# A change to a kernel

A Trainium2 kernel in raw Bass. Each change is traced through the code before it is run; then its result is given, and at the end why.

## The inputs

The reference program's inputs, by name, type and shape:

~~~text
x: float32 [6250, 128]
src: int32 [206250]
dst: int32 [206250]
edge_type_9: int32 [206250]
L0_gnn_W: float32 [128, 128]
L0_gnn_b: float32 [128]
L1_gnn_W_msg: float32 [128, 128]
L1_gnn_b_msg: float32 [128]
L1_gnn_edge_embed: float32 [9, 128]
L1_gnn_W_ih: float32 [384, 128]
L1_gnn_W_hh: float32 [384, 128]
L1_gnn_b_ih: float32 [384]
L1_gnn_b_hh: float32 [384]
~~~

## The kernel

This version passes the check below. Parts that the changes do not touch are left out, as marked.

~~~python
import numpy as np
from contextlib import ExitStack, contextmanager
import concourse.bass as bass
from concourse import mybir
F32, F16, BF16, I32 = mybir.dt.float32, mybir.dt.float16, mybir.dt.bfloat16, mybir.dt.int32
ALU = mybir.AluOpType
ACT = mybir.ActivationFunctionType
AX = mybir.AxisListType.X
N, D, E, TYPES = 6250, 128, 206250, 9
LO = 125
BLOCKS = N // LO
EPS = 1e-5
P = slice(0, LO)
CB = 2
CH = CB * LO
CHUNKS = N // CH
WIN = 2
CHWIN = LO
EDGES_MAX = 128
EDGE = 3 * EDGES_MAX
TA, TB = 3, 3
SLOTS = BLOCKS + TB
WCOLS = WIN * SLOTS
CUTS = (0, 31, 62, 93, CHWIN)
BATCHES = len(CUTS) - 1
BATCH = max(b - a for a, b in zip(CUTS, CUTS[1:]))
QUOTA = 25
# ... lines 28 to 32 left out
RAW = 6
FRING = 6
PARTE = E // LO
HEADS, HLEN = 3125, 66
HPART = HEADS // LO
PAIRS = (CHUNKS + 1) // 2
PNODES = 2 * WIN
REACH = [HLEN + 64 * k for k in range(PNODES)]
# ... lines 41 to 43 left out
STEPS = [(0, 1), (1, 3), (3, 7), (7, 10), (10, PAIRS)]
MAXSTEP = 4
FIRSTHEADS = 13
# ... lines 47 to 52 stand in the diff
XB = BLOCKS // XP
TBATCHES = BLOCKS // TBATCH
# ... lines 55 to 58 left out
SIGNED = [(q, k) for q in range(PAIRS) for k in range(1, PNODES) if PNODES * q + k < BLOCKS]
# ... lines 60 to 75 left out
class Chain:
    def __init__(self, eng, sem):
        self.eng, self.sem, self.base, self.k = eng, sem, 0, 0
    def did(self, ins):
        ins.then_inc(self.sem, 1)
        self.k += 1
        return ins
    def wait(self, but=0):
        self.eng.wait_ge(self.sem, self.base + self.k - but)
    def wait_to(self, k):
        self.eng.wait_ge(self.sem, self.base + k)
    @contextmanager
    def loop(self, i, times, steps):
        before = self.base + self.k
        self.base, self.k = before + steps * i, 0
        yield
        assert self.k == steps, (self.k, steps)
        self.base, self.k = before + steps * times, 0
def over_tiles(eng, body, chain=None, steps=0):
# ... lines 95 to 101 left out
def positive(eng, sem, value):
    if not isinstance(value, int) or value > 0:
        eng.wait_ge(sem, value)
def spread(a, shape):
    return a.unsqueeze(2).broadcast_to(shape)
def gnn(nc, x, edges, dst, dst_heads, w0t, b0, wmt, bm, emb, wiht, whht, bih, bhh, out):
    ctx = ExitStack()
    sems = {name: ctx.enter_context(nc.semaphore(name)) for name in SEMAPHORES}
    def sem(name):
        return sems[name]
# ... lines 112 to 115 left out
    with ctx:
        adj_d = dram("adjacency", (CHUNKS, 128, BLOCKS * CH), F16)
        h1T_d = dram("h1_turned", (CHUNKS, 128, CH), F32)
# ... lines 119 to 121 left out
        x_sb = sb("x_sb", [128, BLOCKS, D], F32)
# ... lines 123 to 128 left out
        HOT = 128 + WCOLS
# ... lines 130 to 132 left out
        combo = hot[:, :, :, 128:HOT]
# ... lines 134 to 136 left out
        fields = sb("fields", [128, FRING, 5, EDGES_MAX], F16)
# ... lines 138 to 141 left out
        iota_w = sb("iota_w", [128, WCOLS], F16)
        iota_lo = sb("iota_lo", [128, 128], F16)
        iota_row = sb("iota_row", [128, LO + 1], F16)
        iota_t = sb("iota_t", [128, 1 + WIN, TB], F16)
        ident = sb("ident", [128, 128], F32)
        identh = sb("identh", [128, 128], F16)
        nidenth = sb("nidenth", [128, 128], F16)
        ones = sb("ones", [128, 128], F32)
        onesh = sb("onesh", [128, 1], F16)
        iota_s = sb("iota_s", [128, PAIRS + 1], F16)
        onesb = sb("onesb", [128, LO], BF16)
        b_parts = sb("b_parts", [128, CB, D], BF16)
# ... lines 154 to 185 left out
        least = sb("least", [128, 1], F32)
# ... lines 187 to 191 left out
        aggr = sb("aggr", [128, CH], F32)
        hst = sb("hst", [128, CH], F32)
# ... lines 194 to 222 left out
        tri, at = carve(early, at, 128)
# ... lines 224 to 226 left out
        raw_dst, at = carve(early.bitcast(I32), 0, PARTE + 1)
        unsorted = early[:, at:at + PARTE // 2].bitcast(F16)
        at += PARTE // 2
        h0 = tabs[1][:, :].bitcast(F32).rearrange("p (b f) -> p b f", f=D)
        rz, at = carve(early, at, 2, CH)
        msgs, at = carve(early, at, CH)
        nin, at = carve(early, at, CH)
# ... lines 234 to 239 stand in the diff
        counted_v = counted_n.rearrange("p (h n) -> p h n", n=CH)
        ps = ctx.enter_context(nc.psum_tensor("ps", [128, 8, 512], F32))
# ... lines 242 to 246 left out
        psRZ = [ps[:, 3 * a, 0:CH] for a in range(2)]
        psN = ps[:, 1, :].rearrange("p (a n) -> p a n", a=2)[:, :, 0:CH]
        psO = ps[P, 2, 0:CB * D].rearrange("p (b f) -> p b f", f=D)
# ... lines 250 to 255 left out
        out_v = out.rearrange("(p b) f -> p b f", p=LO)
# ... lines 257 to 264 left out
        rows_in, erows_in, diag, same, lower, sums, before = (cut(k, 128) for k in range(7))
# ... lines 266 to 295 left out
        def blocks(q):
            return slice(CB * q, CB * q + CB)
# ... lines 298 to 301 left out
        def chunk(m):
            return (CHUNKS - 2, CHUNKS - 1)[m] if m < 2 else m - 2
# ... lines 304 to 311 left out
        def sync_prepare(sp):
            sp.dma_start(heads_i[:, :], dst_heads).then_inc(sem("heads_in"), 16)
            for to, a in ((wm_sb[:, :], wmt), (bm_sb[:, :], bm.partition_broadcast(128)), (embs[:, :], emb),
                          (b0_sb[:, :], b0.partition_broadcast(128)), (bg_i[:, :], bih), (bg_h[:, :], bhh)):
                sp.dma_start(to, a).then_inc(sem("weights_in"), 16)
            sp.wait_ge(sem("ends_set"), 1)
# ... lines 318 to 325 left out
            sp.dma_start(w0_sb[:, :], w0t).then_inc(sem("later_in"), 16)
        def sync_build(sp):
            for c in range(CHUNKS):
                if c >= 2:
                    sp.wait_ge(sem("hst"), c - 1)
                    sp.dma_start(h1T_d[c - 2], hst[:, :]).then_inc(sem("h1T_out"), 16)
                sp.wait_ge(sem("evac"), UNITS * (c + 1))
                par = c % 2
                if c < CHUNKS - 2:
# ... lines 335 to 337 left out
                    sp.dma_start(adj_d[c, LO:128, 0:first], ring[LO:128, par, BLOCKS * CH:SLOTS * CH])\
                      .then_inc(sem(f"adj_out{par}"), 16)
# ... lines 340 to 369 stand in the diff
                q, s = chunk(m), slot(m)
                for j, (a, b) in enumerate(PARTS):
                    sp.wait_ge(sem("used1"), 4 * (m - 2) + j + 1)
# ... lines 373 to 410 stand in the diff
            gp.iota(iota_row[:, :], [[1, LO + 1]], base=KEY, channel_multiplier=0, allow_small_or_imprecise_dtypes=True)
            gp.iota(iota_w[:, :].rearrange("p (d n) -> p d n", d=WIN), [[BLOCKS, WIN], [1, SLOTS]], base=0,
                    channel_multiplier=0, allow_small_or_imprecise_dtypes=True)
            gp.iota(iota_t[:, 0, :], [[1, TA]], base=KEY, channel_multiplier=0, allow_small_or_imprecise_dtypes=True)
            gp.iota(iota_t[:, 1:1 + WIN, :], [[TB, WIN], [1, TB]], base=0, channel_multiplier=0,
                    allow_small_or_imprecise_dtypes=True).then_inc(sem("consts"), 1)
# ... lines 417 to 422 left out
            def run_edges(g):
                gp.wait_ge(sem("run_i"), step_of(g) + 1)
                positive(gp, sem("fields"), g - RAW + 1)
                gp.indirect_dma_start(raw[P, g % RAW, :], None, edges.rearrange("(a n) k -> a (n k)", a=1),
                                      bass.IndirectOffsetOnAxis(run_i[P, g:g + 1], 1)).then_inc(sem(f"runs_in{g % RAW}"), 16)
# ... lines 428 to 437 left out
        def search_heads(v, ch):
# ... lines 439 to 459 left out
            v.tensor_copy(totals[P, :], psCnt[:, PAIRS:PAIRS + 1].broadcast_to([LO, PAIRS])).then_inc(sem("totals"), 1)
            v.wait_ge(sem("counted"), 1)
            ch.did(v.tensor_scalar(row[P, :], psCnt[:, 0:PAIRS], -1.0, 0.0, ALU.add, ALU.max))
            ch.wait()
# ... lines 464 to 470 stand in the diff
            for j in range(JUNK):
                positive(v, sem(f"signs{j}"), len(range(j, signed, JUNK)))
        def search_runs(v, ch, m):
            a, b = STEPS[m]
            n, whole = b - a, min(b, BLOCKS // PNODES)
            v.wait_ge(sem(f"cand_in{m}"), 16 * n)
            ch.did(v.tensor_tensor(below[P, 0:n, :], cand[P, a:b, 0:HLEN], spread(thr[P, a:b], [LO, n, HLEN]), ALU.is_lt))
            ch.wait()
            ch.did(v.tensor_reduce(cnt[P, 0:n], below[P, 0:n, :], AX, ALU.add))
            ch.wait()
            firsts = starts[P, PNODES * a:BLOCKS:PNODES][:, 0:n]
            ch.did(v.tensor_tensor(firsts, row[P, a:b], cnt[P, 0:n], ALU.add))
            signed_waits(v, *max((q, k) for q, k in SIGNED if q < b))
            others = starts[P, PNODES * a:PNODES * whole].rearrange("p (q k) -> p q k", k=PNODES)[:, :, 1:PNODES]
            ch.did(v.scalar_tensor_tensor(others, node_sums[P, a:whole, :], 0.5, row_half[P, a:whole, :], ALU.mult, ALU.add))
            if whole < b:
                ch.did(v.scalar_tensor_tensor(starts[P, PNODES * whole + 1:BLOCKS].unsqueeze(1),
                                              node_sums[P, whole:b, 0:BLOCKS - PNODES * whole - 1], 0.5,
                                              row_half[P, whole:b, 0:BLOCKS - PNODES * whole - 1], ALU.mult, ALU.add))
            ch.wait()
            runs = slice(2 * a, min(2 * b, CHUNKS))
            v.tensor_scalar(run_i[P, runs], starts[P, 0:BLOCKS:WIN][:, runs], 3.0, None, ALU.mult).then_inc(sem("run_i"), 1)
        def unpack_steps(v, ch, g, n):
            at, to = slice(g % RAW, g % RAW + n), slice(g % FRING, g % FRING + n)
# ... lines 495 to 517 left out
            v.scalar_tensor_tensor(f_col, t_n, float(BLOCKS), e_src, ALU.mult, ALU.add).then_inc(sem("fields"), n)
# ... lines 519 to 521 left out
                pass
        def vector_prepare(v, ch):
# ... lines 524 to 535 stand in the diff
            ch.did(v.tensor_copy(b_parts[0:1, 0, :], b0_sb[0:1, :]))
            ch.did(v.tensor_copy(bias_high.bitcast(BF16)[:, 0:D], b0_sb[:, :]))
# ... lines 538 to 556 left out
        def row_stats(v, ch, k, a, b):
            v.wait_ge(sem(f"x_in{k}"), 32)
            for n in range(k * XB + a, k * XB + b):
                ch.did(v.bn_stats(xst[P, n, :], x_sb[P, n, :]))
        def join_stats(v, ch):
# ... lines 562 to 565 left out
            ch.wait(but=1)
            ch.did(v.scalar_tensor_tensor(xdif[P, :], xdif[P, :], D / 4.0, xdif[P, :], ALU.mult, ALU.mult))
            ch.did(v.tensor_scalar(nmean[P, :], xsum[P, :], -0.5, None, ALU.mult))
            ch.wait(but=1)
# ... lines 570 to 589 left out
        def check_sorted(v, ch):
            v.wait_ge(sem("dst_in"), 16)
            ch.did(v.tensor_tensor(unsorted[P, :], raw_dst[P, 1:PARTE + 1], raw_dst[P, 0:PARTE], ALU.is_lt))
            ch.wait()
            ch.did(v.tensor_reduce(flags[P, 1:2], unsorted[P, :], AX, ALU.max))
        def scale_rows(v, ch):
# ... lines 596 to 598 left out
            v.scalar_tensor_tensor(a0[P, :], deg[P, :], 1.0, a0[P, :], ALU.max, ALU.mult).then_inc(sem("a_square"), 1)
# ... lines 600 to 607 left out
            v.tensor_tensor(c0[P, :], nmean[P, :], a0[P, :], ALU.mult).then_inc(sem("scale0"), 1)
# ... lines 609 to 613 left out
        def low_rows(v, t):
            at = slice(TBATCH * t, TBATCH * t + TBATCH)
            v.wait_ge(sem("tab0_hi"), t + 1)
            v.scalar_tensor_tensor(tabv[0][P, at, 1, :], h0[P, at, :], 0.0, tabv[0][P, at, 0, :], ALU.max,
                                   ALU.subtract).then_inc(sem("tab0"), 1)
        def onehots(v, ch, c, b):
# ... lines 620 to 625 left out
            else:
                positive(v, sem("spent"), (BATCHES - 1) * before + k + 1)
            n = CUTS[b + 1] - CUTS[b]
            at = slice(CUTS[b], CUTS[b + 1])
            lo2, col2 = (mch[:, par, k, at, :] for k in range(2))
            even = LO + 1
            ch.did(v.tensor_tensor(
                lohot[:, s, 0:n, 0:even].rearrange("p k (a t) -> p k a t", t=2),
# ... lines 634 to 647 stand in the diff
                            iota_t[:, :, :].unsqueeze(1).broadcast_to([128, n, 1 + WIN, TB]),
                            mch_s[:, par, :, at, :].rearrange("p m k t -> p k m t"),
                            ALU.is_equal).then_inc(sem("onehot"), 1)
        def post0_x_vector(v, ch, k):
            v.wait_ge(sem("psX"), k + 1)
            v.tensor_tensor(x_sb[P, blocks(k), :], psX, x_sb[P, blocks(k), :], ALU.add).then_inc(sem("x1"), 1)
# ... lines 654 to 660 left out
        def post0_norm_vector(v, ch, k):
# ... lines 662 to 664 left out
            v.scalar_tensor_tensor(pnm[P, :], pmv[P, :, 0], -1.0, prs[P, :], ALU.mult, ALU.mult).then_inc(sem("pnm"), 1)
        def vector_build(v, ch):
            for c in range(CHUNKS):
# ... lines 668 to 670 left out
                for b in range(BATCHES):
                    onehots(v, ch, c, b)
                    if c >= 2 and (BATCHES * (c - 2) + b) % AHEAD == 0:
# ... lines 674 to 679 stand in the diff
                            search_runs(v, ch, 2)
                            unpack(v, ch, 1, 2)
                        if b == 2:
                            row_stats(v, ch, 4, 0, XB)
                            join_stats(v, ch)
                            search_runs(v, ch, 3)
                        if b == 3:
                            search_runs(v, ch, 4)
                            scale_rows(v, ch)
# ... lines 689 to 704 stand in the diff
        def add_counts(v, m, j):
            a, b = (CH * k for k in PARTS[j])
# ... lines 707 to 716 left out
        def post1_gate_vector(v, ch, m):
            v.wait_ge(sem("psN"), m + 1)
            v.wait_ge(sem("r"), m + 1)
            positive(v, sem("nn"), m)
            ch.did(v.scalar_tensor_tensor(nin, psN[:, 1, :], bg_h[:, 2:3], rz[:, 0, :], ALU.add, ALU.mult))
            ch.wait()
            v.tensor_tensor(nin, nin, psN[:, 0, :], ALU.add).then_inc(sem("nin"), 1)
        def post1_state_vector(v, ch, m):
            v.wait_ge(sem("z"), m + 1)
            v.wait_ge(sem("nn"), m + 1)
            positive(v, sem("psO"), m)
            ch.did(v.tensor_tensor(hnew, h1c[:, m % 2, :], nn, ALU.subtract))
            ch.wait()
# ... lines 730 to 735 stand in the diff
            v.tensor_tensor(x_sb[P, blocks(q), :], psO, x_sb[P, blocks(q), :], ALU.add).then_inc(sem("result"), 1)
        def fold_counts(v, ch, to, other):
            ch.did(v.tensor_tensor(counted_v[P, :, 0:to], counted_v[P, :, 0:to], counted_v[P, :, other:other + to],
# ... lines 739 to 750 left out
        def vector_layer1(v, ch):
            last = CHUNKS - 1
            v.wait_ge(sem("built"), UNITS * CHUNKS)
            add_counts(v, 0, 0)
            post0_x_vector(v, ch, last)
# ... lines 756 to 762 stand in the diff
                parts = [divmod(i, 4) for i in range(counted, to)]
                counted = to
                add_counts(v, *parts[0])
                add_counts(v, *parts[1])
                post1_gate_vector(v, ch, m - 1)
                add_counts(v, *parts[2])
# ... lines 769 to 774 stand in the diff
            fold_counts(v, ch, 124, 126)
            fold_counts(v, ch, 62, 64)
            post1_gate_vector(v, ch, last - 1)
            fold_counts(v, ch, 32, 32)
            post1_state_vector(v, ch, last - 1)
            compare_degrees(v, ch)
            post1_out_vector(v, last - 1)
# ... lines 782 to 788 stand in the diff
            for k in range(1, PNODES):
                if (q, k) not in SIGNED:
                    continue
                made, j = divmod(SIGNED.index((q, k)), JUNK)
                positive(act, sem(f"signs{j}"), made)
                act.activation(signs[P, j, 0:REACH[k]], cand[P, q, 0:REACH[k]], ACT.Sign, bias=thr_sign[P, q, k:k + 1],
                               scale=-2.0, accum_out=node_sums[P, q, k - 1:k]).then_inc(sem(f"signs{j}"), 1)
        def row_keys(act, g, n):
            at, to = slice(g % RAW, g % RAW + n), slice(g % FRING, g % FRING + n)
# ... lines 798 to 802 left out
        def turn_scalar_steps(act, g):
            par = g % 2
            act.wait_ge(sem("turned"), g + 1)
            positive(act, sem("onehot"), BATCHES * (g - 1))
# ... lines 807 to 809 left out
            act.activation(mch[:, par, 1, :, :], spread(psTurn[:, 1, :], [128, CHWIN, 2]), ACT.Copy,
                           bias=-float(place * WIN * BLOCKS)).then_inc(sem("mch_keys"), 1)
# ... lines 812 to 824 left out
        def evacuate(act, c, u):
# ... lines 826 to 829 left out
            to = lambda k, banks, m: adj[c % 2][:, :, k:k + banks * m].rearrange("p h (b x) -> p h b x", b=banks)
# ... lines 831 to 852 left out
        def post0_aggr_scalar(act, k):
            act.wait_ge(sem("used0"), k + 1)
            positive(act, sem("psX"), k)
            act.activation(by_block(aggr[:, :]), by_node(psD[k % 2]), ACT.Relu, scale=1.0 / HSCALE)\
               .then_inc(sem("aggr"), 1)
# ... lines 858 to 867 left out
        def post0_h1_half(act, k, j):
            ins = act.activation(h1s[P, j, :], x_sb[P, CB * k + j, :], ACT.Relu, bias=pnm[P, j:j + 1],
                                 scale=prs[P, j:j + 1])
            if j == CB - 1:
                ins.then_inc(sem("h1"), 1)
# ... lines 873 to 879 stand in the diff
            if k == 0:
                act.wait_ge(sem("tab0"), BLOCKS // TBATCH)
            act.activation(tabv[1][P, blocks(k), 0, :], psM, ACT.Copy).then_inc(sem("tab_hi"), 1)
        def post0_low_scalar(act, k):
            act.wait_ge(sem("psF"), k + 1)
            act.activation(tabv[1][P, blocks(k), 1, :], psM, ACT.Copy).then_inc(sem("tab_lo"), 1)
# ... lines 886 to 895 left out
        def scalar_main(act):
# ... lines 897 to 906 stand in the diff
            turn_scalar(act, 0)
            search_signs(act, 3)
# ... lines 909 to 952 left out
        def post1_message_scalar(act, m):
            act.wait_ge(sem("used1"), 4 * m + 4)
            positive(act, sem("psZ"), m)
            act.activation(by_block(msgs), by_node(psD[(CHUNKS + m) % 2]), ACT.Copy, scale=ginv[:, 0:1])\
               .then_inc(sem("msg"), 1)
        def post1_gate_scalar(act, m):
            act.wait_ge(sem("psR"), m + 1)
            positive(act, sem("hnew"), m)
            act.activation(rz[:, 0, :], psRZ[0], ACT.Sigmoid, bias=bg[:, 0:1]).then_inc(sem("r"), 1)
            act.wait_ge(sem("psZ"), m + 1)
            act.activation(rz[:, 1, :], psRZ[1], ACT.Sigmoid, bias=bg[:, 1:2]).then_inc(sem("z"), 1)
            act.wait_ge(sem("nin"), m + 1)
            act.activation(nn, nin, ACT.Tanh, bias=bg_i[:, 2:3]).then_inc(sem("nn"), 1)
        def scalar_layer1(act):
            post0_scalar(act, CHUNKS - 1)
# ... lines 968 to 981 stand in the diff
            pe.wait_ge(sem("squares"), 1)
# ... lines 983 to 988 stand in the diff
            positive(pe, sem("mch"), g)
            for k, f in enumerate((F_LO, F_COL, F_TA)):
                pe.matmul(psTurn[:, k, :], fields[P, g % FRING, f, :], identh[P, P], start=True, stop=True)
            pe.matmul(psTurn[:, 3, :], fields[P, g % FRING, F_NODE, :], ident3[P, P], start=True, stop=False)
            pe.matmul(psTurn[:, 3, :], fields[P, g % FRING, F_TA, :], nident3[P, P], start=False, stop=False)
            pe.matmul(psTurn[:, 3, :], fields[P, g % FRING, F_TYPE, :], identh[P, P], start=False, stop=True)\
              .then_inc(sem("turned"), 1)
        def build_window(pe, c, w):
# ... lines 997 to 999 left out
            if k == 0:
                pe.wait_ge(sem("onehot"), BATCHES * c + b + 1)
# ... lines 1002 to 1010 left out
        def product0(pe, c, first, last):
            for i in range(first, last):
                h, s = divmod(i, 2)
                mm = pe.matmul(psD[c % 2], tabv[0][P, h, s, :], adj[c % 2][P, h, :], start=i == 0,
                               stop=i == 2 * BLOCKS - 1)
                if i == 2 * BLOCKS - 1:
                    mm.then_inc(sem("used0"), 1)
        def post0_x_tensor(pe, k):
            pe.wait_ge(sem("aggr"), k + 1)
            positive(pe, sem("tab_lo"), k)
            if k == 0:
                pe.wait_ge(sem("later_in"), 16)
# ... lines 1023 to 1033 left out
        def post0_table_tensor(pe, k):
            pe.wait_ge(sem("hst"), k + 1)
# ... lines 1036 to 1044 left out
        SENT = [0, 14, 38, 60, 80, 100]
        def tensor_build(pe):
            for c in range(CHUNKS):
                sent = 0
                for w in range(CHWIN):
                    build_window(pe, c, w)
                    if c == 0 and w == CUTS[2]:
                        pe.wait_ge(sem("gsc_set"), 1)
                        pe.matmul(psG, gsc[0:1, :], ones[0:1, 0:1], start=True, stop=True).then_inc(sem("g_col"), 1)
                    if c == 0 and w == 3 * QUOTA:
                        turn_tensor(pe, 1)
# ... lines 1056 to 1065 stand in the diff
                            positive(pe, sem("aggr"), c - 2)
                        b, k = divmod(w, QUOTA)
                        to = (SENT[1] * (k - 11) // (QUOTA - 12) if b == 0 else
                              SENT[b] + (SENT[b + 1] - SENT[b]) * (k + 1) // QUOTA)
                        product0(pe, c - 1, sent, to)
                        sent = to
# ... lines 1072 to 1078 stand in the diff
            pe.wait_ge(sem("aggr"), CHUNKS - 2)
            steps = (post0_x_tensor, post0_turn_tensor, post0_table_tensor, post0_low_tensor)
            for a, b, post in zip((0, 16, 50, 60, 70), (16, 50, 60, 70, 100), steps + (None,)):
# ... lines 1082 to 1104 stand in the diff
            for j in range(CB):
                last = pe.transpose(psO[:, j, :], hnew[:, LO * j:LO * (j + 1)], ident[:, :])
            last.then_inc(sem("psO"), 1)
        LAST0 = {8: post0_x_tensor, 26: post0_turn_tensor, 31: post0_table_tensor, 36: post0_low_tensor}
        def tensor_layer1(pe):
# ... lines 1110 to 1112 left out
            for m in range(CHUNKS):
                bank = (CHUNKS + m) % 2
                if m:
                    positive(pe, sem("msg"), m - 1)
                else:
                    pe.wait_ge(sem("aggr"), CHUNKS - 1)
                for j, (a, b) in enumerate(PARTS):
                    if m >= 2:
                        pe.wait_ge(sem(f"load{slot(m)}_{j}"), 16 * (m // 2))
                    for h in range(a, b):
# ... lines 1123 to 1129 left out
                            last.then_inc(sem("used1"), 1)
                        if m == 0 and h in LAST0:
# ... lines 1132 to 1140 stand in the diff
        def general_sync(sp):
            sp.dma_start(flat_e[P, :], edges[0:E, :].rearrange("(p n) k -> p (n k)", p=LO)).then_inc(sem("Gflat_in"), 16)
            sp.dma_start(x_sb[P, :, :], x_v).then_inc(sem("Gx_in"), 16)
            sp.wait_ge(sem("Gtab_zero"), 1)
            zero = tabs[0][:, :].bitcast(F32)[P, 0:(N + LO) // LO * D // 3]
            for k in range(2):
                rows = sum_d[k].rearrange("(p r) f -> p (r f)", p=LO)
# ... lines 1148 to 1153 left out
            def sums_in(L, n):
                positive(sp, sem(f"Gturned{L}"), n)
                sp.dma_start(sum_in[P, :, :], sum_v[L][:, blocks(n), :]).then_inc(sem(f"Gsum_in{L}"), 16)
            sp.wait_ge(sem("Gadded0"), 16 * PARTE)
            for n in range(CHUNKS):
                sums_in(0, n)
                sp.wait_ge(sem("Gtbs"), n + 1)
                sp.dma_start(table_v[:, blocks(n), :], Gtbs[P, :, :]).then_inc(sem("Gtable1_out"), 16)
            sp.wait_ge(sem("Gadded1"), 16 * PARTE)
            for n in range(CHUNKS):
                sums_in(1, n)
                sp.wait_ge(sem("Gresult"), n + 1)
                sp.dma_start(out_v[:, blocks(n), :], x_sb[P, blocks(n), :]).then_inc(sem("Gout"), 16)
# ... lines 1167 to 1203 left out
        def general_gpsimd(gp):
# ... lines 1205 to 1208 left out
            gp.affine_select(out=before[:, :], in_=before[:, :], compare_op=ALU.is_gt, fill=0.0, base=0,
                             pattern=[[-1, 128]], channel_multiplier=1)
            gp.iota(trash_c, [[1, 1]], base=N, channel_multiplier=1,
                    allow_small_or_imprecise_dtypes=True).then_inc(sem("Gconst"), 1)
            gp.wait_ge(sem("Gsum_zero"), 96)
            gp.wait_ge(sem("Gemb_out"), 16)
            for L in range(2):
# ... lines 1216 to 1219 left out
                def tile(t):
                    gp.wait_ge(sem("Gindex"), t + 1 + PARTE * L)
                    gp.sem_inc(sem("Gconst"), 1)
                    gp.indirect_dma_start(rows_in[0:NE, :], None, table_d,
                                          bass.IndirectOffsetOnAxis(isrc[0:NE, :], 0)).then_inc(sem(f"Grows{L}"), 16)
                    if L:
                        gp.indirect_dma_start(erows_in[0:NE, :], None, emb_d,
                                              bass.IndirectOffsetOnAxis(itype[0:NE, :], 0)).then_inc(sem("Gerows"), 16)
                    gp.wait_ge(sem("Gsums"), t + 1 + PARTE * L)
# ... lines 1229 to 1302 left out
        def general_post0_vector(v, ch, n):
# ... lines 1304 to 1322 left out
            v.scalar_tensor_tensor(pnm[P, :], pmv[P, :, 0], -0.5, prs[P, :], ALU.mult, ALU.mult).then_inc(sem("Gpnm"), 1)
# ... lines 1324 to 1327 left out
        def general_post1_vector(v, ch, n):
# ... lines 1329 to 1343 left out
            v.tensor_tensor(x_sb[P, blocks(n), :], GpsM, x_sb[P, blocks(n), :], ALU.add).then_inc(sem("Gresult"), 1)
        def general_tensor(pe):
# ... lines 1346 to 1355 left out
            for L in range(2):
                def tile(t):
                    pe.wait_ge(sem("Gdiag"), t + 1 + PARTE * L)
                    pe.matmul(GpsA[0:NE, 0:NE], ones[0:NE, 0:NE], diag[0:NE, 0:NE], start=True, stop=True)\
                      .then_inc(sem("Gacross"), 1)
                    pe.wait_ge(sem("Gsame"), t + 1 + PARTE * L)
# ... lines 1362 to 1395 left out
        def general_post1_tensor(pe, n):
# ... lines 1397 to 1407 left out
            pe.matmul(GpsN[:, 1, :], whh_sb[:, w], h, start=True, stop=True).then_inc(sem("GpsN"), 1)
            pe.wait_ge(sem("Ghnew"), n + 1)
            positive(pe, sem("Gresult"), n)
            for j in range(CB):
                last = pe.transpose(GpsM[:, j, :], Ghnew[:, LO * j:LO * (j + 1)], ident[:, :])
            last.then_inc(sem("GpsO"), 1)
        block = ctx.enter_context(nc.Block())
        def branch(eng, general):
# ... lines 1416 to 1422 stand in the diff
            sync_prepare(sp)
# ... lines 1424 to 1430 stand in the diff
            scalar_layer1(act)
# ... lines 1432 to 1438 left out
            ch = Chain(v, sem("v_chain"))
# ... lines 1440 to 1470 left out
~~~

## The check

Each version is built for the chip and then run in the instruction-level simulator with its race detector on. The run must end, and the outputs must be finite and agree with the reference within bounds. A version can fail by a data race, a semaphore race, a deadlock, NaN or inf, wrong values, a read of memory that it has not written, or a refusal by the build. The simulator fills memory that was never written with NaN and refuses most reads of bytes that still belong to an earlier tile.

## Change 1, to the kernel above

~~~diff
--- before.py
+++ after.py
@@ -47,6 +47,7 @@
 MAGIC = 12582912.0
 KEY = 1025
 HSCALE = 4096.0
+ORDER_AT = 2
 PARTS = [(0, 13), (13, 26), (26, 38), (38, BLOCKS)]
 TBATCH = 10
 XP = 5
@@ -234,6 +235,7 @@
         nn, at = carve(early, at, CH)
         hnew, at = carve(early, at, CH)
         h1c, at = carve(early, at, 2, CH)
+        old_part, new_share = hst[:, :], aggr[:, :]
         words = raw[:, :, :].rearrange("p g n -> p (g n)").bitcast(F32)
         wih_sb, whh_sb = words[:, 0:3 * D], words[:, 3 * D:6 * D]
         counted_n = work[:, 0:BLOCKS * CH // 2].bitcast(F16)
@@ -340,30 +342,31 @@
                 else:
                     sp.dma_start(ring[LO:128, par, 0:TB * CH], ring[LO:128, par, BLOCKS * CH:SLOTS * CH])\
                       .then_inc(sem("types_moved"), 16)
+                if c == CHUNKS - 2:
+                    sp.wait_ge(sem("fields"), CHUNKS)
+                    for to, a in ((wih_sb, wiht), (whh_sb, whht)):
+                        sp.dma_start(to, a).then_inc(sem("later_in"), 16)
             sp.wait_ge(sem("scaled"), 1)
             for k in range(TA):
                 sp.dma_start(tabv[1][LO + k:LO + k + 1, 0:TB, :, :], embh[TB * k:TB * (k + 1), :, :])\
                   .then_inc(sem("emb_in"), 16)
-            for k in range(CHUNKS - 2, CHUNKS):
-                sp.wait_ge(sem("hst"), k + 1)
-                sp.dma_start(h1T_d[k], hst[:, :]).then_inc(sem("h1T_out"), 16)
+            sp.wait_ge(sem("used0"), CHUNKS)
+            for m in range(2):
+                sp.wait_ge(sem("hst"), chunk(m) + 1)
+                sp.dma_start(h1c[:, m, :], hst[:, :]).then_inc(sem(f"h1c_in{m}"), 16)
         def sync_h1(sp, m):
-            sp.wait_ge(sem("h1T_out"), 16 * CHUNKS)
+            sp.wait_ge(sem("h1T_out"), 16 * (CHUNKS - 2))
             positive(sp, sem("hnew"), m - 1)
             sp.dma_start(h1c[:, m % 2, :], h1T_d[chunk(m)]).then_inc(sem(f"h1c_in{m % 2}"), 16)
         def sync_result(sp, m):
             sp.wait_ge(sem("result"), m + 1)
             q = chunk(m)
             sp.dma_start(out_v[:, blocks(q), :], x_sb[P, blocks(q), :]).then_inc(sem("out"), 16)
+        def last_result(eng, rows):
+            eng.wait_ge(sem("result"), CHUNKS)
+            q = chunk(CHUNKS - 1)
+            eng.dma_start(out_v[rows, blocks(q), :], x_sb[rows, blocks(q), :]).then_inc(sem("out"), 16)
         def sync_layer1(sp):
-            sp.wait_ge(sem("fields"), CHUNKS)
-            for to, a in ((wih_sb, wiht), (whh_sb, whht)):
-                sp.dma_start(to, a).then_inc(sem("later_in"), 16)
-            sp.wait_ge(sem("used0"), CHUNKS)
-            halo = bass.AP(tensor=dst.tensor, offset=dst.offset, ap=[[PARTE, LO], [1, PARTE + 1]])
-            sp.dma_start(raw_dst[P, :], halo).then_inc(sem("dst_in"), 16)
-            sync_h1(sp, 0)
-            sync_h1(sp, 1)
             sp.wait_ge(sem("adj_out0"), 48 * 12)
             sp.wait_ge(sem("adj_out1"), 48 * 11)
             for m in range(2, CHUNKS):
@@ -373,38 +376,41 @@
                     sp.wait_ge(sem("added"), 4 * (m - 2) + j + 1)
                     sp.dma_start(ring[:, s, a * CH:b * CH], adj_d[q, :, a * CH:b * CH]).then_inc(sem(f"load{s}_{j}"), 16)
                 sync_h1(sp, m)
+                if m == ORDER_AT:
+                    halo = bass.AP(tensor=dst.tensor, offset=dst.offset, ap=[[PARTE, LO], [1, PARTE + 1]])
+                    sp.dma_start(raw_dst[P, :], halo).then_inc(sem("dst_in"), 16)
                 if m >= 4:
                     sync_result(sp, m - 4)
-            for m in range(CHUNKS - 4, CHUNKS):
+            for m in range(CHUNKS - 4, CHUNKS - 1):
                 sync_result(sp, m)
             sp.wait_ge(sem("emb_in"), 16 * TA)
+            last_result(sp, slice(0, 112))
         def gpsimd_main(gp):
-            gp.iota(iota_lo[:, :], [[1, 128]], base=0, channel_multiplier=0, allow_small_or_imprecise_dtypes=True)
-            gp.iota(iota_s[:, :], [[PNODES, PAIRS + 1]], base=0, channel_multiplier=0, allow_small_or_imprecise_dtypes=True)\
+            gp.iota(iota_s[:, :], [[PNODES, PAIRS + 1]], base=0, channel_multiplier=0, allow_small_or_imprecise_dtypes=True)
+            gp.iota(iota_lo[:, :], [[1, 128]], base=0, channel_multiplier=0, allow_small_or_imprecise_dtypes=True)\
               .then_inc(sem("iotas"), 1)
-            gp.memset(ones[:, :], 1.0)
             gp.memset(tri, 1.0)
-            gp.memset(ident[:, :], 0.0).then_inc(sem("consts0"), 1)
+            gp.memset(ident[:, :], 0.0)
+            gp.memset(ones[:, :], 1.0).then_inc(sem("consts0"), 1)
+            gp.wait_ge(sem("consts0"), 1)
+            gp.affine_select(out=tri, in_=tri, compare_op=ALU.is_gt, fill=0.0, base=0,
+                             pattern=[[1, 128]], channel_multiplier=-1).then_inc(sem("consts0"), 1)
+            gp.affine_select(out=ident[:, :], in_=ident[:, :], compare_op=ALU.not_equal, fill=1.0, base=0,
+                             pattern=[[-1, 128]], channel_multiplier=1).then_inc(sem("consts0"), 1)
             gp.iota(thr[:, :], [[PNODES, PAIRS]], base=0, channel_multiplier=BLOCKS, allow_small_or_imprecise_dtypes=True)
             gp.iota(thr_sign[:, :, :].rearrange("p q k -> p (q k)"), [[2, PAIRS * PNODES]], base=-1,
                     channel_multiplier=2 * BLOCKS, allow_small_or_imprecise_dtypes=True)
             gp.iota(half, [[0, PAIRS], [32, PNODES - 1]], base=REACH[1] // 2, channel_multiplier=0,
                     allow_small_or_imprecise_dtypes=True)
             gp.memset(node_sums, -1024.0)
+            gp.memset(least[:, :], 2e-35)
             gp.memset(starts[:, BLOCKS:BLOCKS + 1], float(E)).then_inc(sem("ends_set"), 1)
-            gp.wait_ge(sem("consts0"), 1)
-            gp.affine_select(out=tri, in_=tri, compare_op=ALU.is_gt, fill=0.0, base=0,
-                             pattern=[[1, 128]], channel_multiplier=-1)
-            gp.affine_select(out=ident[:, :], in_=ident[:, :], compare_op=ALU.not_equal, fill=1.0, base=0,
-                             pattern=[[-1, 128]], channel_multiplier=1).then_inc(sem("consts0"), 1)
-            gp.wait_ge(sem("consts0"), 2)
+            gp.wait_ge(sem("consts0"), 3)
             gp.tensor_scalar(nidenth[:, :], ident[:, :], -1.0, None, ALU.mult)
             gp.tensor_copy(identh[:, :], ident[:, :])
             gp.tensor_scalar(ident3[:, :], ident[:, :], float(TB), None, ALU.mult)
             gp.tensor_scalar(nident3[:, :], ident[:, :], -float(TB), None, ALU.mult)
             gp.iota(beyond[:, :], [[WIN, AHEAD]], base=KEY + WIN, channel_multiplier=0, allow_small_or_imprecise_dtypes=True)
-            gp.memset(onesb[:, :], 1.0)
-            gp.memset(least[:, :], 2e-35)
             gp.memset(b_parts[:, :, :], 0.0)
             gp.iota(thr_key[:, :], [[WIN, CHUNKS]], base=-KEY, channel_multiplier=BLOCKS,
                     allow_small_or_imprecise_dtypes=True)
@@ -464,7 +470,7 @@
             ch.did(v.tensor_scalar(row[P, :], row[P, :], float(HLEN), None, ALU.mult))
             ch.wait()
             v.tensor_copy(row_i[P, :], row[P, :]).then_inc(sem("rows_i"), 1)
-            v.wait_ge(sem("consts"), 1)
+            v.wait_ge(sem("ends_set"), 1)
             ch.did(v.tensor_tensor(row_half[P, :, :], half[P, :, :], spread(row[P, :], [LO, PAIRS, PNODES - 1]), ALU.add))
         def signed_waits(v, q, k):
             signed = SIGNED.index((q, k)) + 1
@@ -524,12 +530,10 @@
             v.memset(epst[:, :], EPS)
             search_heads(v, ch)
             weight_squares(v, ch)
+            search_runs(v, ch, 0)
+            v.wait_ge(sem("consts"), 1)
             split_bias(v, ch)
-            v.wait_ge(sem("consts"), 1)
-            search_runs(v, ch, 0)
             row_stats(v, ch, 0, 0, XB)
-            search_runs(v, ch, 1)
-            row_stats(v, ch, 1, 0, XB)
             unpack(v, ch, 0, 1)
             scale_weights(v, ch)
         def split_bias(v, ch):
@@ -634,14 +638,11 @@
                 iota_row[:, 0:even].rearrange("p (n t) -> p n t", t=2).unsqueeze(1)
                     .broadcast_to([128, n, even // 2, 2]),
                 lo2.unsqueeze(2).broadcast_to([128, n, even // 2, 2]), ALU.is_equal))
-            for d in range(WIN):
-                cols = slice(SLOTS * d, SLOTS * d + BLOCKS)
-                ch.did(v.tensor_tensor(
-                    combo[:, s, 0:n, cols].rearrange("p k (a t) -> p k a t", t=2),
-                    iota_w[:, cols].rearrange("p (n t) -> p n t", t=2).unsqueeze(1)
-                        .broadcast_to([128, n, BLOCKS // 2, 2]),
-                    col2.unsqueeze(2).broadcast_to([128, n, BLOCKS // 2, 2]), ALU.is_equal))
-            ch.wait(but=WIN)
+            blocks_of = lambda a: a.rearrange("p k (d h) -> p k d h", d=WIN)[:, :, :, 0:BLOCKS]
+            ch.did(v.tensor_tensor(blocks_of(combo[:, s, 0:n, :]),
+                                   blocks_of(iota_w[:, :].unsqueeze(1).broadcast_to([128, n, WCOLS])),
+                                   col2.unsqueeze(2).broadcast_to([128, n, BLOCKS, 2]), ALU.is_equal))
+            ch.wait(but=1)
             if b == 0:
                 v.wait_ge(sem("mch"), c + 1)
             v.tensor_tensor(typehot[:, s, 0:n, :, :],
@@ -674,6 +675,8 @@
                         next(steps, None)
                     if c == 0:
                         if b == 0:
+                            row_stats(v, ch, 1, 0, XB)
+                            search_runs(v, ch, 1)
                             row_stats(v, ch, 2, 0, XB)
                         if b == 1:
                             row_stats(v, ch, 3, 0, XB)
@@ -689,16 +692,18 @@
                     if c == 1:
                         if b < TBATCHES - ON_ACT:
                             rows_vector(v, ch, ON_ACT + b)
-                        if b:
+                        if 1 <= b <= 2:
                             low_rows(v, b - 1)
+                        if b == 2:
+                            low_rows(v, 2)
                     if c >= 2 and b == 2:
                         post0_x_vector(v, ch, c - 2)
                     if c >= 2 and b == BATCHES - 1:
                         post0_norm_vector(v, ch, c - 2)
                 if c == 1:
+                    for t in range(3, TBATCHES):
+                        low_rows(v, t)
                     unpack(v, ch, AHEAD, AHEAD)
-                    for t in range(BATCHES - 1, TBATCHES):
-                        low_rows(v, t)
             scale_embedding(v, ch)
             post0_x_vector(v, ch, CHUNKS - 2)
             post0_norm_vector(v, ch, CHUNKS - 2)
@@ -730,6 +735,16 @@
             ch.did(v.tensor_tensor(hnew, rz[:, 1, :], hnew, ALU.mult))
             ch.wait()
             v.tensor_tensor(hnew, nn, hnew, ALU.add).then_inc(sem("hnew"), 1)
+        def last_state_vector(v, ch, m):
+            v.wait_ge(sem("z"), m + 1)
+            positive(v, sem("psO"), m)
+            ch.did(v.tensor_tensor(old_part, rz[:, 1, :], h1c[:, m % 2, :], ALU.mult))
+            ch.did(v.tensor_scalar(new_share, rz[:, 1, :], -1.0, 1.0, ALU.mult, ALU.add))
+            ch.wait()
+            v.wait_ge(sem("nn"), m + 1)
+            ch.did(v.tensor_tensor(hnew, new_share, nn, ALU.mult))
+            ch.wait()
+            v.tensor_tensor(hnew, old_part, hnew, ALU.add).then_inc(sem("hnew"), 1)
         def post1_out_vector(v, m):
             q = chunk(m)
             v.wait_ge(sem("psO"), m + 1)
@@ -756,7 +771,6 @@
             post0_norm_vector(v, ch, last)
             for j in range(1, 4):
                 add_counts(v, 0, j)
-            check_sorted(v, ch)
             counted = 4
             for m in range(1, last):
                 to = 4 * (m + 1) + max(0, m + 5 - last)
@@ -769,6 +783,8 @@
                 post1_state_vector(v, ch, m - 1)
                 add_counts(v, *parts[3])
                 post1_out_vector(v, m - 1)
+                if m == ORDER_AT + 1:
+                    check_sorted(v, ch)
                 for part in parts[4:]:
                     add_counts(v, *part)
             v.wait_ge(sem("added"), 4 * CHUNKS)
@@ -782,7 +798,7 @@
             post1_gate_vector(v, ch, last)
             v.wait_ge(sem("flag_sum"), 1)
             v.tensor_scalar(flag_i[:, :], psFlag, 0.0, None, ALU.is_gt).then_inc(sem("flag_set"), 1)
-            post1_state_vector(v, ch, last)
+            last_state_vector(v, ch, last)
             post1_out_vector(v, last)
         def search_signs(act, q):
             act.wait_ge(sem(f"cand_in{step_of(2 * q)}"), 16 * (STEPS[step_of(2 * q)][1] - STEPS[step_of(2 * q)][0]))
@@ -873,7 +889,9 @@
         def post0_hst_scalar(act, k):
             act.wait_ge(sem("psT"), k + 1)
             positive(act, sem("psM"), k)
-            positive(act, sem("h1T_out"), 16 * k)
+            positive(act, sem("h1T_out"), 16 * min(k, CHUNKS - 2))
+            if k == CHUNKS - 1:
+                act.wait_ge(sem("h1c_in0"), 16)
             act.activation(hst[:, :], psT, ACT.Copy).then_inc(sem("hst"), 1)
         def post0_high_scalar(act, k):
             act.wait_ge(sem("psM"), k + 1)
@@ -897,10 +915,12 @@
             act.wait_ge(sem("heads_in"), 16)
             load_x(act, 0)
             load_x(act, 1)
+            act.wait_ge(sem("consts0"), 1)
+            act.activation(onesb[:, :], ones[:, 0:LO], ACT.Sign)
+            act.wait_ge(sem("ends_set"), 1)
+            search_signs(act, 0)
             act.wait_ge(sem("sq_sum"), 1)
-            act.wait_ge(sem("consts"), 1)
             act.activation(gsc[:, :], psB, ACT.Sqrt, bias=least[:, :]).then_inc(sem("wm_norm"), 1)
-            search_signs(act, 0)
             search_signs(act, 1)
             search_signs(act, 2)
             row_keys(act, 0, 1)
@@ -968,14 +988,15 @@
             for m in range(CHUNKS):
                 post1_message_scalar(act, m)
                 post1_gate_scalar(act, m)
+            last_result(act, slice(112, LO))
         def tensor_prepare(pe):
-            pe.wait_ge(sem("consts"), 1)
             for j in range(HPART):
                 if j in (0, FIRSTHEADS):
                     pe.wait_ge(sem("headhots"), 1 if j == 0 else 2)
                 last = pe.matmul(psCnt, headhot[P, j, 0:LO], below_head[P, j, :], start=j == 0, stop=False,
                                  skip_group_check=True)
             last.then_inc(sem("hist"), 1)
+            pe.wait_ge(sem("consts0"), 3)
             pe.wait_ge(sem("totals"), 1)
             pe.matmul(psCnt[:, 0:PAIRS], tri[P, P], totals[P, :], start=False, stop=True, skip_group_check=True)\
               .then_inc(sem("counted"), 1)
@@ -983,6 +1004,7 @@
             pe.matmul(psB, ones[:, :], sq[:, 0, :], start=True, stop=False)
             pe.matmul(psB, ones[0:TYPES, :], sq[0:TYPES, 1, :], start=False, stop=False)
             pe.matmul(psB, ones[0:1, :], sq[0:1, 2, :], start=False, stop=True).then_inc(sem("sq_sum"), 1)
+            pe.wait_ge(sem("consts"), 1)
             turn_tensor(pe, 0)
         def turn_tensor(pe, g):
             pe.wait_ge(sem("fields"), g + 1)
@@ -1056,10 +1078,10 @@
                     if c and w == UNIT and c + 1 < CHUNKS:
                         turn_tensor(pe, c + 1)
                     if c == 1 and w in (CUTS[2] - 1, CUTS[3] - 1):
-                        t = 0 if w < CUTS[2] else 1
                         pe.wait_ge(sem("evac"), UNITS)
-                        pe.wait_ge(sem("tab0"), t + 1)
-                        product0(pe, 0, 2 * TBATCH * t, 2 * TBATCH * (t + 1))
+                        for t in ((0,) if w < CUTS[2] else (1, 2)):
+                            pe.wait_ge(sem("tab0"), t + 1)
+                            product0(pe, 0, 2 * TBATCH * t, 2 * TBATCH * (t + 1))
                     if c >= 2 and w >= 12:
                         if w == 12:
                             pe.wait_ge(sem("evac"), UNITS * c)
@@ -1072,7 +1094,7 @@
                     if c >= 2 and w in POST0:
                         POST0[w](pe, c - 2)
                 if c == 1:
-                    for t in range(2, TBATCHES):
+                    for t in range(3, TBATCHES):
                         pe.wait_ge(sem("tab0"), t + 1)
                         product0(pe, 0, 2 * TBATCH * t, 2 * TBATCH * (t + 1))
             pe.wait_ge(sem("evac"), UNITS * CHUNKS)
@@ -1082,23 +1104,35 @@
                 product0(pe, CHUNKS - 1, a, b)
                 if post:
                     post(pe, CHUNKS - 2)
-        def post1_gates_tensor(pe, m):
-            pe.wait_ge(sem("msg"), m + 1)
+        def post1_gates_waits(pe, m):
             positive(pe, sem("z"), m)
             positive(pe, sem("nin"), m)
             if m == 0:
                 pe.wait_ge(sem("later_in"), 48)
             pe.wait_ge(sem(f"h1c_in{m % 2}"), 16 * (m // 2 + 1))
+        def gate_weights(w, a):
+            return w[:, D * a:D * (a + 1)]
+        def post1_gates_tensor(pe, m):
+            pe.wait_ge(sem("msg"), m + 1)
+            post1_gates_waits(pe, m)
             h = h1c[:, m % 2, :]
-            def gate(a):
-                w = slice(D * a, D * (a + 1))
-                pe.matmul(psRZ[a], wih_sb[:, w], msgs, start=True, stop=False)
-                return pe.matmul(psRZ[a], whh_sb[:, w], h, start=False, stop=True)
-            gate(0).then_inc(sem("psR"), 1)
-            w = slice(2 * D, 3 * D)
-            pe.matmul(psN[:, 0, :], wih_sb[:, w], msgs, start=True, stop=True)
-            pe.matmul(psN[:, 1, :], whh_sb[:, w], h, start=True, stop=True).then_inc(sem("psN"), 1)
-            gate(1).then_inc(sem("psZ"), 1)
+            pe.matmul(psRZ[0], gate_weights(wih_sb, 0), msgs, start=True, stop=False)
+            pe.matmul(psRZ[0], gate_weights(whh_sb, 0), h, start=False, stop=True).then_inc(sem("psR"), 1)
+            pe.matmul(psN[:, 0, :], gate_weights(wih_sb, 2), msgs, start=True, stop=True)
+            pe.matmul(psN[:, 1, :], gate_weights(whh_sb, 2), h, start=True, stop=True).then_inc(sem("psN"), 1)
+            pe.matmul(psRZ[1], gate_weights(wih_sb, 1), msgs, start=True, stop=False)
+            pe.matmul(psRZ[1], gate_weights(whh_sb, 1), h, start=False, stop=True).then_inc(sem("psZ"), 1)
+        def last_gates_old_tensor(pe, m):
+            post1_gates_waits(pe, m)
+            h = h1c[:, m % 2, :]
+            pe.matmul(psRZ[0], gate_weights(whh_sb, 0), h, start=True, stop=False)
+            pe.matmul(psN[:, 1, :], gate_weights(whh_sb, 2), h, start=True, stop=True)
+            pe.matmul(psRZ[1], gate_weights(whh_sb, 1), h, start=True, stop=False)
+        def last_gates_new_tensor(pe, m):
+            pe.wait_ge(sem("msg"), m + 1)
+            pe.matmul(psRZ[0], gate_weights(wih_sb, 0), msgs, start=False, stop=True).then_inc(sem("psR"), 1)
+            pe.matmul(psN[:, 0, :], gate_weights(wih_sb, 2), msgs, start=True, stop=True).then_inc(sem("psN"), 1)
+            pe.matmul(psRZ[1], gate_weights(wih_sb, 1), msgs, start=False, stop=True).then_inc(sem("psZ"), 1)
         def post1_turn_tensor(pe, m):
             pe.wait_ge(sem("hnew"), m + 1)
             positive(pe, sem("result"), m)
@@ -1132,9 +1166,11 @@
                             LAST0[h](pe, CHUNKS - 1)
                     if m and j == 1:
                         post1_gates_tensor(pe, m - 1)
+                    if m == CHUNKS - 1 and j == 2:
+                        last_gates_old_tensor(pe, m)
                     if m and j == 3:
                         post1_turn_tensor(pe, m - 1)
-            post1_gates_tensor(pe, CHUNKS - 1)
+            last_gates_new_tensor(pe, CHUNKS - 1)
             pe.wait_ge(sem("mismatch"), 1)
             pe.matmul(psFlag, over[P, 0:1], ones[P, 0:1], start=True, stop=True).then_inc(sem("flag_sum"), 1)
             post1_turn_tensor(pe, CHUNKS - 1)
@@ -1416,7 +1452,7 @@
             eng.wait_ge(sem("flag_set"), 1)
             flag = eng.value_load(flag_i[0:1, 0:1], min_val=0, max_val=1)
             with eng.If(flag == 1):
-                eng.wait_ge(sem("out"), 16 * CHUNKS)
+                eng.wait_ge(sem("out"), 16 * (CHUNKS + 1))
                 general(eng)
         @block.sync
         def _(sp):
@@ -1424,7 +1460,7 @@
             sync_build(sp)
             sync_layer1(sp)
             branch(sp, general_sync)
-            sp.wait_ge(sem("out"), 16 * CHUNKS)
+            sp.wait_ge(sem("out"), 16 * (CHUNKS + 1))
         @block.scalar
         def _(act):
             scalar_main(act)
~~~

### Trace

1. Hunks in order.
 - `ORDER_AT = 2`; `old_part`, `new_share` alias `hst`, `aggr`.
 - sync_build: weight loads into `raw` at c = 23; the last two h1 chunks go `hst` -> `h1c` directly; `h1T_out` totals 23 stores.
 - sync_layer1: `raw_dst` load at m = 2; last result split over SP and ACT.
 - gpsimd: reordered constants, `consts0` reaches 3, `least` under `ends_set`, `onesb` moved to ACT.
 - Vector prepare: `ends_set` replaces `consts`; `search_runs(0)` earlier, `search_runs(1)` in the build.
 - onehots: one instruction writes both halves of `combo`.
 - low_rows and product0: batch 2 earlier.
 - `last_state_vector`; `check_sorted` at m = 3; `hst` waits; ACT preamble; PE waits; last gates split; `out` totals 16 * 26.

2. `h1T_out`. SP stores chunk c - 2 for c = 2..24, so chunks 0..22, 23 increments of 16. `sync_h1` waits 16 * (25 - 2), equal. ACT at k = 1 waits 16, at k = 12 waits 192, at k = 23 waits 368, all reachable. k = 24 waits 368 plus `h1c_in0` >= 16. SP sends `hst` for m = 0 after `hst` >= 24, when it holds chunk 23, and ACT does not overwrite it until that DMA lands. For m = 1 it waits `hst` >= 25.

3. Is there a cycle through `used0` >= 25? The last product0 calls are in the PE's build tail and interleave only post0 of chunk 23. The post0 steps of chunk 24 are in layer 1 at h = 8, 26, 31, 36. So `used0` 25 does not need `hst` 25. The h1c bytes lie in `early`, and the wait for `used0` >= CHUNKS stands before both new DMAs as it did before the old ones. Closed.

4. Weights into `raw`. 768 fp32 are 3072 bytes, slots 0 and 1 of 1536 bytes each. The wait is `fields` >= 25, the same guard as before. Chunk 24's fields are needed by `turn_tensor(24)` inside PE's c = 23, and SP stands after `evac` UNITS * 24, so nothing circular arises. `later_in` reaches 16, then 48. The k = 0 wait for 16 happens around c = 2, long before c = 23.

5. `raw_dst`. SP issues it at m = 2 after `hnew` >= 1, produced in vector iteration m = 1. Vector reads it at m = 3. The loads of m = 2 need `used1` 4 and `added` 4, which precede. `unsorted` and `raw_dst` are carved apart from rz, msgs and h1c. No cycle.

6. `out`. sync_result in the loop covers 0..20, then 21..23, making 24; two split DMAs give 26 = CHUNKS + 1. Rows 0..111 and 112..124 are disjoint, and both wait `result` >= 25.

7. GpSimd constants. tri, ident and ones are set, increment 1, wait 1, selects give 2 and 3. PE waits 3 before tri. ACT waits 1 before `ones`. ident's consumers on Pool wait 3. `thr`, `thr_sign`, `half`, `node_sums` and `least` all precede the memset that raises `ends_set`; Vector waits that before `row_half`, ACT before `search_signs(0)` and the Sqrt. PE waits `consts` before `turn_tensor(0)`, where identh and ident3 are read; Vector waits it before `split_bias`, where b_parts is written over the memset.

8. `act.activation(onesb[:, :], ones[:, 0:LO], ACT.Sign)` has no increment. Who reads onesb? No printed line does; b_parts suggests the post0 bias product, behind `aggr` >= 1. That increment comes from a later ACT instruction, and the Trainium skill (PSUM page, engine vs sequencer instructions) calls ScalarE's queue strict FIFO. `post0_h1_half` publishes its first half the same way. Sign(1.0) is 1.0, exact in bf16.

9. ACT no longer waits `consts`. `row_keys` could read `thr_key`; its body is left out, and `run_i` for step 0 no longer implies `consts`. turn_scalar is safe through `fields`, which Vector raises after its wait. The row_keys point stays undecided by printed lines.

10. Preparation order. Vector's `search_runs(0)` waits for signs of q = 0; ACT now makes those before `sq_sum`, needing `cand_in0` and `ends_set`. Those need search_heads, with the PE matmuls up to `counted` that it waits for, and Pool. ACT's signs 1 and 2 need gathers, not `search_runs(1)`. `unpack(0, 1)` needs run 0, step 0. `unpack(1, 2)` needs chunk 2, step 1; `search_runs(1)` now runs at b = 0, before b = 1. Closed.

11. onehots. `blocks_of` gives [128, n, 2, 50] with steps 53 and 1; iota_w there holds 50d + h, the right value. The second input is `col2.unsqueeze(2).broadcast_to([128, n, BLOCKS, 2])`, shape [128, n, 50, 2]. Do the transposed trailing counts give wrong values? Both copies in the last dim are the same key: `spread(psTurn[:, 1, :], [128, CHWIN, 2])`. Every one of the 100 elements per k is that key, so order is immaterial. The count agrees and each operand has three free dims. Whether the builder insists on equal shapes is not shown; the Trainium skill does not say. `ch.wait(but=1)` leaves combo out and covers lohot, as `but=WIN` did with two combos.

12. Batch 2. Vector b = 2 runs low_rows(1) and (2), needing `tab0_hi` 3. rows_vector(ON_ACT + b) stands earlier in each trip, so h0 of batch 2 is issued for any ON_ACT from 0. PE at w = 92 waits `tab0` 3, and onehots of b = 3 come after low_rows(2). A cycle would need ACT's high half of batch 2 queued behind windows past 92; ACT's order is left out. PE's batches are 0 at w = 61, 1 and 2 at 92, 3 and 4 after the loop: each once, in order.

13. Last gates. At m = 24, j = 2, PE waits `z` 24, `nin` 24, `h1c_in0` 16 * 13. psR, psN and psZ of 23 were issued at j = 1. Vector reaches `post1_gate_vector(23)` after its counts, whose loads for m = 24 depend on `used1` up to 92, not on PE's own m = 24. `sync_h1(24)` needs `hnew` 23. No cycle. psRZ banks 0 and 3 were read before `z` 24, and psN before `nin` 24. Bank 2 alone is written by the turn of 23. The start on psN[:, 0] clears bits in bank 1 but not data (Trainium skill, PSUM page), and psN[:, 1] is already complete. The RZ groups keep their bits, as no printed matmul starts in banks 0 or 3 between; psD's bank lines are left out.

14. `last_state_vector`. z*h + (1 - z)*n equals the old form. Are hst and aggr free? The hst DMA into h1c[1] completed before gates(1), which precedes `z` 25. The PE reads of hst and aggr for chunk 24 precede the layer-1 products of m = 24 in the chain. h1c[0] is covered by PE's wait through `z`. hnew waits `psO` 24, and both temporaries are behind `ch.wait()`.

15. No fault is established. Riskiest new access is the write of `old_part` over `hst`, closed by `z` 25 through `h1c_in1`. Open doubts are the permuted shape of step 11, ACT's place for batch 2, and row_keys' constants. The forecast is a pass.

Verdict before the run: it passes the check (chance of passing: 72 in 100).

### Result

The version passed the check.

## Why change 1 passed

A near version failed with a data race:

~~~text
RaceCondition: Single-core race (core 0)
WRITE(b_parts) without proper synchronization with prior op WRITE(b_parts) which is Pool instruction #24, but this WRITE is only synchronized with Pool instructions through #18.
Prior Instruction I-3356 :  PL Memset out=[dt.bfloat16@b_parts_set:[[256, 128], [1, 256]]] mode=Const constant=0 
Current Instruction I-3752 : DVE TensorCopy out=[dt.bfloat16@b_parts_set:[[256, 1], [1, 128]]] in=[dt.float32@b0_sb_set:[[128, 1], [1, 128]]]  update:S[v_chain]++1
~~~

From that version to this one:

~~~diff
--- before.py
+++ after.py
@@ -532,7 +532,7 @@
             weight_squares(v, ch)
             search_runs(v, ch, 0)
+            v.wait_ge(sem("consts"), 1)
             split_bias(v, ch)
             row_stats(v, ch, 0, 0, XB)
-            v.wait_ge(sem("consts"), 1)
             unpack(v, ch, 0, 1)
             scale_weights(v, ch)
~~~

The place that could most easily break is the bias row. Vector's `v.tensor_copy(b_parts[0:1, 0, :], b0_sb[0:1, :])` writes over part of what Pool clears with `gp.memset(b_parts[:, :, :], 0.0)`. Before the change, `search_heads` itself waited for `consts`. Now it waits only for `ends_set`, raised by the `starts` memset, which Pool issues before the `b_parts` memset. What remains is `v.wait_ge(sem("consts"), 1)` just before `split_bias(v, ch)`; `consts` is raised by the last `iota_t` iota, after that memset.

The near version had this wait after `split_bias`. Its message names the `b_parts` memset as Pool instruction #24 and says Vector is ordered only through #18. Counting compute instructions in the printed Pool code, the `starts` memset stands six before the `b_parts` memset, so #18 is likely the one that raises `ends_set`. The same counting makes the moved wait cover #24.

The deciding rule, that a write over another engine's write must be ordered after it, comes from the message. That the later increment covers the earlier memset rests on the Trainium skill's GPSIMD page: each core works through its share in turn, and an instruction completes when all eight cores are done.

On a chip. No chip run of this version is shown, and a pass in the simulator leaves that open.

The trace in hindsight. The forecast was right. Step 7 decided it: "Vector waits it before `split_bias`, where b_parts is written over the memset" is exactly the line that the near version lacked in that place. Step 15 ranked the write over `hst` as riskiest; the near run shows the bias row was the one that broke.



The pass settles, for build and simulator, the transposed key shape of step 11, the batch 2 order of step 12 and the constants of `row_keys` in step 9. Those doubts rested on left-out lines or an unseen builder rule. Step 8's reader of `onesb` and the left-out `psD` bank lines in step 13 were likewise guessed or unseen; the run found no fault there.

To carry over. When a wait is replaced by one on an earlier increment of the same engine, list every instruction between the two increments and check that each reader or overwriter of their outputs, and each overwriter of their inputs, still has the later wait, or another that covers that instruction, before it, not just somewhere after.
